# A change to a kernel

A Trainium2 kernel in raw Bass. Each change is traced through the code before it is run; then its result is given, and at the end why.

## The inputs

From the reference program:

~~~python
kernel_name = 'mk_lm_tower_d1_tok_ids768_r4_43e9fb'
~~~

The reference program's inputs, by name, type and shape:

~~~text
x: int32 [64, 128]
L0_tok_weight: float32 [50257, 192]
L0_attn_gate1: float32 []
L0_attn_in_proj_w: float32 [1030, 192]
L0_attn_conv_w: float32 [640, 4]
L0_attn_conv_b: float32 [640]
L0_attn_dt_bias: float32 [6]
L0_attn_A_log: float32 [6]
L0_attn_D: float32 [6]
L0_attn_norm_w: float32 [384]
L0_attn_out_proj_w: float32 [192, 384]
L0_ffn_Wsc: float32 [192, 4]
L0_ffn_bsc: float32 [4]
L0_ffn_W1c: float32 [4, 192, 768]
L0_ffn_b1c: float32 [4, 768]
L0_ffn_W2c: float32 [4, 768, 192]
L0_ffn_b2c: float32 [4, 192]
L0_ffn_Wsu: float32 [192, 4]
L0_ffn_bsu: float32 [4]
L0_ffn_W1u: float32 [4, 192, 768]
L0_ffn_b1u: float32 [4, 768]
L0_ffn_W2u: float32 [4, 768, 192]
L0_ffn_b2u: float32 [4, 192]
~~~

## The kernel

This version passes the check below. Parts that the changes do not touch are left out, as marked.

~~~python
from contextlib import ExitStack
import concourse.bass as bass
from concourse import mybir
F32 = mybir.dt.float32
I32 = mybir.dt.int32
BF16 = mybir.dt.bfloat16
ALU = mybir.AluOpType
ACT = mybir.ActivationFunctionType
AX = mybir.AxisListType
ds = bass.ds
P = 128
SEQS, L = 64, 128
NT = SEQS * L
# ... lines 14 to 27 left out
CAP = NT // NE
# ... lines 29 to 33 left out
TL = UT * P
TT = tuple((n // TL + NE + 1) // 2 for n in (NT, NT - CAP))
LEAST = (NT // (2 * TL), 1)
# ... lines 37 to 42 left out
PER = 4
EARLY = 8
FIRST = 2
# ... lines 46 to 63 left out
def wait(eng, sem, value):
    if not (isinstance(value, int) and value <= 0):
        eng.wait_ge(sem, value)
def wait_apart(eng, sem, value, marks):
    if not (isinstance(value, int) and value <= 0):
        eng.wait_ge(sem, value)
        if not isinstance(value, int):
            eng.sem_inc(marks, 1)
class Chain:
    def __init__(self, eng, sem, turn, steps):
        self.eng, self.sem, self.base, self.steps, self.n = eng, sem, turn * steps, steps, 0
    def __call__(self, ins, marks=None):
        self.n += 1
        ins.then_inc(self.sem, 1)
        if marks is None:
            self.eng.wait_ge(self.sem, self.base + self.n)
        else:
            wait_apart(self.eng, self.sem, self.base + self.n, marks)
# ... lines 82 to 84 left out
    def join(self, to=None):
        self.eng.wait_ge(self.sem, self.base + (self.n if to is None else to))
# ... lines 87 to 104 left out
def pipeline(body, turns=LAST_SSD + 1):
    for t in range(turns):
        body(t, *groups(t))
def build(nc, A, out):
    with ExitStack() as ctx:
# ... lines 110 to 138 left out
        turn_of = [sb(f"turn_of{m}", [1, 2, 2 * TT[m] + 2], I32) for m in range(2)]
# ... lines 140 to 142 left out
        trow = sb("trow", [1, 4, 2 * TT[0] + 2])
        slot_u = sb("slot_u", [P, SEQS], I32)
        iota = sb("iota", [1, 2 * TT[0] + 2])
# ... lines 146 to 185 left out
        st2, mv2 = sb("st2", [P, GS, 6], c=a), sb("mv2", [P, GS, 2], c=a)
        rstd2, shift2, minus2, var2 = (sb(n, [P, GS], c=a) for n in ("rstd2", "shift2", "minus2", "var2"))
        dl, el, pk = (sb(n, [P, 2 * GS, 2, NE], c=a) for n in ("dl", "el", "pk"))
        oh = sb("oh", [P, 2 * GS, 2, NE], c=a)
        m8, e8, s8 = (sb(n, [P, 2 * GS, 2], c=a) for n in ("m8", "e8", "s8"))
        dst = sb("dst", [P, 2 * GS, NE], c=a)
        dest = sb("dest", [P, 2 * GS], c=a)
        desti = sb("desti", [P, 2, 2 * GS], I32, c=a)
        a.close()
        ids, ids_s = sb("ids", [P, 2, UT, LINE], I32), sb("ids_s", [P, 2, UT, LINE], I32)
        xg = sb("xg", [P, 2, UT, 2 * D])
        w1a_t, w1b_t = sb("w1a_t", [P, 2, F]), sb("w1b_t", [P, 2, FH])
        fx_a, fx_b = sb("fx_a", [P, TL]), sb("fx_b", [P, TL])
        ht = sb("ht", [P, 2, FC, TL])
        osb, res = sb("osb", [P, 2, UT, D]), sb("res", [P, 2, UT, D])
        og = sb("og", [P, 2, UT, D])
        key, cmp_, eqk = sb("key", [P, NE, SEQS]), sb("cmp_", [P, NE, SEQS]), sb("eqk", [P, NE, SEQS])
        scn, tmp = sb("scn", [P, NE, SEQS]), sb("tmp", [P, NE, SEQS])
        thr, cand, tot, step, need = (sb(n, [P, NE]) for n in ("thr", "cand", "tot", "step", "need"))
        base, won, got, lost, above_n = (sb(n, [P, NE]) for n in ("base", "won", "got", "lost", "above_n"))
        cnt_s = sb("cnt_s", [P, NE], BF16)
        zero = sb("zero", [P, SEQS])
        drop = sb("drop", [P, SEQS])
        slotf = sb("slotf", [P, SEQS])
        NC = NE * SEQS + NE
        cnt_a, cnt_b, ones_b, lt_b = (sb(n, [P, w], BF16) for n, w in (("cnt_a", NC), ("cnt_b", NC), ("ones_b", P), ("lt_b", P)))
        w1a_u = sb("w1a_u", [P, NE * F])
        w1b_u = sb("w1b_u", [P, NE * FH])
        w2s_u = sb("w2s_u", [P, NE * FC * D])
        b1s_u, b2s_u = sb("b1s_u", [P, NE * FC]), sb("b2s_u", [P, NE * D])
        tp, mm0, mm1, sg0, sg1, cx, yb, misc = (bank(n) for n in ("tp", "mm0", "mm1", "sg0", "sg1", "cx", "yb", "misc"))
        mm = [mm0, mm1]
        def tile_bank(g, m):
            return (mm0, mm1, sg0, sg1, cx, yb, mm0, mm1)[m] if g == 0 else mm[m % 2]
        hid, outp = ((mm0, mm1), (sg0, sg1)), (cx, yb)
        PFC, OUTC = 0, 128
        s_ids, s_wa, s_wc, s_wu, s_fill = sem("token_ids"), sem("weights_a"), sem("weights_c"), sem("weights_u"), sem("lists_filled")
        s_clear = sem("fill_values")
        s_const, s_prep, s_pe_, s_sig = sem("constants"), sem("prepared"), sem("exp_a_log"), sem("exp_gate")
        s_idx, s_q, s_rd = sem("gather_index"), sem("quant_scale"), sem("rounded")
        s_gath = [sem(f"gathered{p}") for p in range(2)]
        s_vr = sem("var1_s")
        s_ve, s_rstd, s_rs1, s_xn, s_hx = sem("stats1"), sem("rstd1_s"), sem("norm1_s"), sem("xn_s"), sem("hx_s")
        s_tr1, s_xt = sem("transposed1"), sem("xt_s")
        s_mm, s_ci, s_cv, s_xbc, s_z = sem("projected"), sem("conv_started"), sem("conv_done"), sem("xbc_s"), sem("z_s")
        s_zc = sem("z_copied")
        s_nr2 = sem("norm2_s")
        s_dab, s_u, s_dt = sem("dt_abs"), sem("dt_exp"), sem("dt_s")
        s_side, s_sdc, s_sdt = sem("side_products"), sem("side_copied"), sem("side_transposed")
        s_ct, s_rows, s_sg, s_e, s_cx, s_xd, s_m, s_yp, s_yd, s_y2 = (sem(n) for n in (
            "step_sums", "step_sum_rows", "seg_sums", "decays", "cb_and_x", "xd_s", "mixed", "y_product", "y_read", "y_gated"))
        s_sq, s_sd, s_rs, s_o, s_h1, s_ve2, s_rstd2, s_xn2 = (sem(n) for n in (
            "y_squared", "side_values", "rms", "out_product", "h1_s", "stats2", "rstd2_s", "xn2_s"))
        s_d, s_el, s_oh, s_pf, s_dest = (sem(n) for n in (
            "logits", "router_exp", "one_hot", "prefixes", "dest_s"))
        s_st = [sem(f"stored{p}") for p in range(2)]
        s_sc = [sem(f"listed{p}") for p in range(2)]
        c_pool = sem("pool_chain")
        ch = {n: sem(f"chain_{n}") for n in STEPS}
        s_cmp, s_cnt, s_tab, s_slot = sem("compared"), sem("counted"), sem("tiles_listed"), sem("slots_found")
        s_su = [sem(f"listed_u{p}") for p in range(2)]
        s_dts, s_free = sem("dt_values"), sem("stage_a_done")
        s_early = sem("early_units_listed")
        marks_dve, marks_pe, marks_pool, marks_act, marks_sp = (
            sem(f"marks_{n}") for n in ("dve", "pe", "pool", "act", "sp"))
        c_setup, c_find = sem("chain_setup"), sem("chain_lists")
        block = ctx.enter_context(nc.Block())
        hr_by_seq = hr_dram[0:NT, :].rearrange("(b l) c -> l b c", l=L)
        s_mean, s_wot, s_wots, s_fused, s_wy = (sem(n) for n in (
            "route_means", "w_out_transposed", "w_out_turned", "route_fused", "route_weights"))
        s_xw, s_lg = sem("route_from_x"), sem("route_values")
        n_wa = 16 * 21
        n_w = 16 * (2 + 4 * NE)
        f_w, f_t, f_x, f_m1, f_ge, f_m2, f_r, f_o = (sem(n) for n in (
            "unit_weights", "unit_transposed", "unit_x", "unit_hidden_product", "unit_gelu", "tile_out_product",
            "unit_rest", "tile_out"))
        f_id, f_is, f_g, f_og, f_s = ([sem(f"{n}{v}") for v in range(2)] for n in (
            "unit_ids", "unit_ids_kept", "unit_gathered", "unit_out_gathered", "unit_scattered"))
        def turn_count(eng, m):
            return LEAST[m] + eng.value_load(turns_n[m][0:1, 0:1], min_val=0, max_val=TT[m] - LEAST[m])
# ... lines 266 to 276 stand in the diff
                return m, i, 0
            if m == 1 and isinstance(i, int) and i == 0:
                m, i = 0, before
            return m, i - 1, (v - lag) % 2
        def load_biases(eng, to, names, done):
            for dst_, name in zip(to, names):
                eng.dma_start(dst_[:, :], A[name]).then_inc(done, 16)
        def load_expert(eng, e, to, names, done):
            w1a_, w1b_, w2_ = to
            w1, w2 = (A[n] for n in names)
            eng.dma_start(w1a_[:, ds(e * F, F)], w1[ds(e, 1), 0:P, :].rearrange("e p f -> p (e f)")).then_inc(done, 16)
            for n in range(2):
                eng.dma_start(w1b_[n * DB:(n + 1) * DB, ds(e * FH, FH)],
                              w1[ds(e, 1), P:D, n * FH:(n + 1) * FH].rearrange("e p f -> p (e f)")).then_inc(done, 16)
            eng.dma_start(w2_[:, ds(e * FC * D, FC * D)].rearrange("p (c n) -> p c n", c=FC),
                          w2[ds(e, 1), :, :].rearrange("e (c p) n -> p (e c) n", p=P)).then_inc(done, 16)
        def experts_sp(sp, store):
            def lists_ready(m):
                sp.wait_ge(s_tab, m + 1)
                if m == 0:
                    sp.wait_ge(s_fill, 80)
                    for p in range(2):
                        sp.wait_ge(s_sc[p], listed(p, BATCHES))
                else:
                    for p in range(2):
                        sp.wait_ge(s_su[p], 16 * (LIST_V[p] * LIST_T + (1 - p) * (SEQS - sum(LIST_V) * LIST_T)))
            def load_ids(to, m, i, v, done):
                row = sp.value_load(turn_of[m][0:1, 0, ds(2 * i + v, 1)], min_val=0, max_val=NLIST - TL)
                rows = (list_c, list_u)[m][ds(row, TL), :].rearrange("(p t) o -> p t o", t=UT)
                sp.dma_start(to[:, v, :, :], rows).then_inc(done, 16)
            before = [0]
            def body(m, i, v, turn_):
                wait_apart(sp, f_g[v], 16 * UT * turn_, marks_sp)
                load_ids(ids, m, i, v, f_id[v])
                if not (isinstance(turn_, int) and turn_ < 1):
                    wait_apart(sp, f_s[v], 16 * UT * (turn_ - 1), marks_sp)
                    bm, bi, bv = unit_back(m, i, v, before[0], 2)
                    load_ids(ids_s, bm, bi, bv, f_is[v])
            sp.wait_ge(s_early, 1)
            sp.wait_ge(s_fill, 80)
            for p in range(2):
                sp.wait_ge(s_sc[p], listed(p, KNOWN))
            sp.wait_ge(s_mm, (XT + ZT) * NG)
            turn(0, 0, 0, body)
            store(LAST_SSD, *groups(LAST_SSD))
            store(NG + 2, *groups(NG + 2))
            turn(0, 1, 1, body)
            store(NG + 3, *groups(NG + 3))
            for i in range(FIRST, EARLY // 2):
                turn(0, i, i, body)
            lists_ready(0)
            before[0] = turns(sp, 0, EARLY // 2, 0, body)
            lists_ready(1)
            turn(1, 0, before[0], body)
            n = turns(sp, 1, 1, before[0], body)
            for v in range(2):
                wait_apart(sp, f_s[v], 16 * UT * (before[0] + n - 1), marks_sp)
                load_ids(ids_s, 1, n - 1, v, f_is[v])
        @block.sync
        def _(sp):
            sp.dma_start(xids[:, :], A["x_t"]).then_inc(s_ids, 16)
            for dst_, src in (
                (win_a[:, :], A["w_in"][0:P, :]), (win_b[0:DB, :], A["w_in"][P:D, :]), (win_b[DB:P, :], A["w_in"][P:D, :]),
                (cw[:, :, :], A["conv_w"].rearrange("(m p) k -> p m k", p=P)),
                (cb[:, :], A["conv_b"]),
                (nega[:, :], A["a_log"]), (dskip[:, :], A["d_skip"]),
                (nw[:, :], A["norm_w"]), (gate[:, :], A["gate"]),
                (wo[:, :, :], A["w_out"].rearrange("(m p) n -> p m n", p=P)),
                (wr_a[:, :], A["w_route"][0:P, :]), (wr_b[:, :], A["w_route"][P:D, :]),
                (wd_a[:, :], A["w_dt"][0:P, :]), (wd_b[:, :], A["w_dt"][P:D, :]),
                (wq[:, :], A["w_sq"]), (side_c[:, :], A["side_c"]), (b_route[:, :], A["b_route"]),
                (seg_c[:, :, :], A["seg_c"].rearrange("p (k n) -> p k n", k=2)),
                (w4[:, :], A["w4"]), (iota[:, :], A["iota"]), (base_e[:, :], A["base_e"]),
            ):
                sp.dma_start(dst_, src).then_inc(s_wa, 16)
            sp.wait_ge(s_clear, 1)
            sp.dma_start(hr_dram[NT:NT + P, :], zrow[:, :]).then_inc(s_fill, 16)
            sp.wait_ge(s_xn, 1)
            load_biases(sp, (b1s, b2s), ("b1c", "b2c"), s_wc)
            for e in range(NE):
# ... lines 357 to 365 left out
            def body(t, g1, g2, g3, g4, g5):
                if g5 is not None:
                    sp.wait_ge(s_xn2, g5 + 1)
                    if g2 is not None:
                        sp.wait_ge(s_ci, XT * g2 + 5)
                    sp.dma_start(hr_by_seq[:, GS * g5:GS * (g5 + 1), :], hr[:, g5 % 2, :, :]).then_inc(s_st[g5 % 2], 16)
            pipeline(body, LAST_SSD)
            experts_sp(sp, body)
        @block.gpsimd
        def _(pool):
# ... lines 376 to 421 left out
            def body(t, g1, g2, g3, g4, g5):
# ... lines 423 to 445 left out
                    nc.gpsimd.tensor_tensor(rs[:, :], sd[:, slot, :, MSR], neghalf[:, :], ALU.pow).then_inc(s_rs, 1)
                def route_y():
                    if g4 is None:
                        return
                    to = lgt[:, (g4 + 1) % RING, :, :]
                    pool.wait_ge(s_rs, g4 + 1)
                    route_link(nc.gpsimd.tensor_tensor(yw[:, :, :], sd[:, slot, :, R8:R8 + 2 * NE], by_row(rs[:, :]), ALU.mult))
                    pool.wait_ge(s_xw, g4 + 1)
                    route_link(nc.gpsimd.tensor_tensor(yw[:, :, :], yw[:, :, :], to, ALU.add))
                def route():
                    if g4 is None:
                        return
                    to = lgt[:, (g4 + 1) % RING, :, :]
                    route_link(nc.gpsimd.tensor_tensor(yw[:, :, :], yw[:, :, :], by_row(rstd2[:, :]), ALU.mult))
                    route_link(nc.gpsimd.tensor_tensor(to, yw[:, :, :], b_route[:, :].unsqueeze(1).broadcast_to([P, GS, 2 * NE]),
                                                       ALU.add))
                    route_link.end()
                    pool.sem_inc(s_lg, 1)
                def norm2():
                    if g4 is None:
                        return
                    pool.wait_ge(s_ve2, g4 + 1)
                    nc.gpsimd.tensor_tensor(rstd2[:, :], var2[:, :], neghalf[:, :], ALU.pow).then_inc(s_rstd2, 1)
                    pool.wait_ge(s_rstd2, g4 + 1)
                    nc.gpsimd.tensor_tensor(shift2[:, :], minus2[:, :], rstd2[:, :], ALU.mult).then_inc(s_nr2, 1)
                    route()
                def list_tokens(part=None):
                    of, g = listed_turn(t)
                    if of is None:
                        return
                    b, first = of
                    n, p = GS * (g + 1 - first), b % 2
                    if g == 0:
                        pool.wait_ge(s_fill, 80)
                    pool.wait_ge(s_dest, CREDIT + b + 1)
                    for j in range(n) if part is None else range(part * n // 2, (part + 1) * n // 2):
                        nc.gpsimd.indirect_dma_start(
                            out=list_c[:, :], out_offset=bass.IndirectOffsetOnAxis(ap=desti[:, p, j:j + 1], axis=0),
                            in_=tok[:, GS * first + j, :], in_offset=None).then_inc(s_sc[p], 16)
                if t > LAST_SSD:
                    return rms, route_y, norm2, list_tokens
                if t == LAST_SSD:
                    for p in range(2):
                        pool.wait_ge(s_st[p], CREDIT + 16 * (KNOWN - p))
                    pool.wait_ge(s_mm, (XT + ZT) * NG)
                    for v in range(2):
                        gather_unit(0, 0, v, 0)
                    gate_y(0)
                    gate_y(1)
                    rms()
                    route_y()
                    gate_y(2)
                    gate_y(3)
                    norm2()
                    list_tokens()
                    return
                gate_y(0)
                list_tokens(0)
                rms()
                gate_y(1)
                if t + 2 < NG:
                    gather(t + 2)
                route_x()
                route_y()
                gate_y(2)
                norm2()
                list_tokens(1)
                gate_y(3)
                if t + 1 < NG:
                    norm1(t + 1)
            def list_columns(p, columns):
                for c in columns:
                    nc.gpsimd.indirect_dma_start(
                        out=list_u[:, :], out_offset=bass.IndirectOffsetOnAxis(ap=slot_u[:, c:c + 1], axis=0),
                        in_=tok[:, c, :], in_offset=None,
                        bounds_check=NE * LIST - 1, oob_is_err=False).then_inc(s_su[p], 16)
            def list_dropped(i, p):
                c0 = i * sum(LIST_V) + p * LIST_V[0]
                list_columns(p, range(c0, c0 + LIST_V[p]))
            before = [0]
            def gather_unit(m, i, v, turn_):
                unit = 2 * turn_ + v
                wait_apart(pool, f_id[v], 16 * (turn_ + 1), marks_pool)
                if m == 0 or isinstance(i, int):
                    wait_apart(pool, f_r, unit - 1, marks_pool)
                wait_apart(pool, f_t, unit - 1, marks_pool)
                rows = hr_dram[0:KNOWN_ROWS, :] if isinstance(unit, int) and unit < EARLY else hr_dram[:, :]
                for t in range(UT):
                    nc.gpsimd.indirect_dma_start(
                        out=xg[:, v, t, :], out_offset=None, in_=rows,
                        in_offset=bass.IndirectOffsetOnAxis(ap=ids[:, v, t, 0:1], axis=0)).then_inc(f_g[v], 16)
            def gather_out(v, turn_):
                wait_apart(pool, f_is[v], 16 * (turn_ + 1), marks_pool)
                wait_apart(pool, f_r, 2 * turn_ + v - 1, marks_pool)
                for t in range(UT):
                    nc.gpsimd.indirect_dma_start(
                        out=og[:, v, t, :], out_offset=None, in_=out_rows,
                        in_offset=bass.IndirectOffsetOnAxis(ap=ids_s[:, v, t, 0:1], axis=0),
                        bounds_check=NT - 1, oob_is_err=False).then_inc(f_og[v], 16)
            def scatter_unit(v, turn_):
                wait_apart(pool, f_is[v], 16 * (turn_ + 1), marks_pool)
                for t in range(UT):
                    wait_apart(pool, f_o, UT * (2 * turn_ + v) + t + 1, marks_pool)
                    nc.gpsimd.indirect_dma_start(
                        out=out_rows, out_offset=bass.IndirectOffsetOnAxis(ap=ids_s[:, v, t, 0:1], axis=0),
                        in_=osb[:, v, t, :], in_offset=None, bounds_check=NT - 1, oob_is_err=False).then_inc(f_s[v], 16)
            def common_landed():
                for v in range(2):
                    wait_apart(pool, f_s[v], 16 * UT * before[0], marks_pool)
            def unit_body(m, i, v, turn_):
                gather_unit(m, i, v, turn_)
                back = turn_ - 2 + v
                if not (isinstance(back, int) and back < 0):
                    scatter_unit(1 - v, back)
            def listing(m, i, v, turn_):
                unit_body(m, i, v, turn_)
                list_dropped(i - LISTING, v)
            for g in range(2):
                gather(g)
            nc.gpsimd.iota(tok[:, :, :], pattern=[[L, SEQS], [0, LINE]], base=0, channel_multiplier=1)
            nc.gpsimd.memset(zrow[:, :], 0.0)
            norm1(0)
            nc.gpsimd.memset(fill[:, :], DUMMY).then_inc(s_clear, 1)
            pool.wait_ge(s_clear, 1)
            pipeline(body)
            rms, route_y, norm2, list_tokens = body(NG + 2, *groups(NG + 2))
            rms()
            route_y()
            unit_body(0, 1, 0, 1)
            norm2()
            gather_unit(0, 1, 1, 1)
            list_tokens()
            scatter_unit(0, 0)
            _, _, _, list_tokens = body(NG + 3, *groups(NG + 3))
            unit_body(0, 2, 0, 2)
            list_tokens()
            unit_body(0, 2, 1, 2)
            turn(0, 3, 3, unit_body)
            for p in range(2):
                wait_apart(pool, s_st[p], CREDIT + 16 * (NG // 2), marks_pool)
            with pool.Fori(4, LISTING) as i:
                turn(0, i, i, unit_body)
            unit_body(0, LISTING, 0, LISTING)
            wait_apart(pool, s_slot, 1, marks_pool)
            list_dropped(0, 0)
            list_columns(0, range(LIST_T * sum(LIST_V), SEQS))
            listing(0, LISTING, 1, LISTING)
            for i in range(LISTING + 1, LISTING + LIST_T):
                turn(0, i, i, listing)
            before[0] = turns(pool, 0, LISTING + LIST_T, 0, unit_body)
# ... lines 596 to 610 stand in the diff
            for v in range(2):
                gather_out(v, n - 1)
            for v in range(2):
                scatter_unit(v, n - 1)
            for v in range(2):
                wait_apart(pool, f_s[v], 16 * UT * n, marks_pool)
        @block.scalar
        def _(act):
            act.wait_ge(s_const, 1)
            nc.scalar.activation(rows_t[:, 0:1], ones[:, 0:1], ACT.Exp)
            def rounded(g):
                act.wait_ge(s_q, g + 1)
                wait(act, s_hx, g)
                for j in range(GS):
                    last = nc.scalar.activation(h0[:, j, :], gath[:, g % 2, j, :], ACT.Identity, bias=magic[:, 0:1],
                                                scale=q1[:, 2, j:j + 1])
                last.then_inc(s_rd, 1)
            def body(t, g1, g2, g3, g4, g5):
                def decays(j):
                    if g3 is None:
                        return
                    act.wait_ge(s_sg, GS * g3 + j + 1)
                    wait(act, s_m, GS * g3 + j - 1)
                    for n, bank_ in enumerate((sg0, sg1)):
                        last = nc.scalar.activation(dec[:, j % 2, HPB * n:HPB * (n + 1), :],
                                                    bank_[:, 0:HPB * P].rearrange("p (h s) -> p h s", h=HPB), ACT.Exp)
                    last.then_inc(s_e, 1)
                def start(m):
                    if g2 is None:
                        return
                    p = g2 % 2
                    if m == 0:
                        wait(act, s_yd, GS * (g2 - 1))
                    elif m == XT:
                        wait(act, s_y2, GS * (g2 - 1))
                    act.wait_ge(s_mm, (XT + ZT) * g2 + m + 1)
                    if m < XT:
                        nc.scalar.activation(xbc[:, p, m, :], tile_bank(g2, m)[:, :], ACT.Identity, bias=cb[:, m:m + 1],
                                             scale=cw[:, m, TAPS - 1:TAPS]).then_inc(s_ci, 1)
                    elif m == XT:
                        nc.scalar.copy(zs[:, p, m - XT, :], tile_bank(g2, m)[:, :]).then_inc(s_zc, 1)
                    else:
                        nc.scalar.activation(zs[:, p, m - XT, :], tile_bank(g2, m)[:, :], ACT.Silu).then_inc(s_zc, 1)
                def silus():
                    if g2 is None:
                        return
                    p = g2 % 2
                    act.wait_ge(s_cv, XT * (g2 + 1))
                    nc.scalar.activation(xbc[:, p, :, :], xbc[:, p, :, :], ACT.Silu).then_inc(s_xbc, 1)
                    act.wait_ge(s_zc, ZT * g2 + 1)
                    nc.scalar.activation(zs[:, p, 0, :], zs[:, p, 0, :], ACT.Silu).then_inc(s_z, 1)
                def sum_rows():
                    if g2 is None:
                        return
                    act.wait_ge(s_ct, g2 + 1)
                    sums_ = sg1[:, HPB * P:(HPB + 1) * P]
                    nc.scalar.activation(rows_t[:, :], sums_, ACT.Identity, bias=seg_c[:, 1, 6:7], scale=seg_c[:, 0, 6:7])
                    for n in range(2 * HPB):
                        last = nc.scalar.activation(rows_s[:, n // HPB, n % HPB, :], sums_, ACT.Identity,
                                                    bias=seg_c[:, 1, n:n + 1], scale=seg_c[:, 0, n:n + 1])
                    last.then_inc(s_rows, 1)
                def normed():
                    if g1 is None:
                        return
                    act.wait_ge(s_rs1, g1 + 1)
                    wait(act, s_tr1, 2 * g1)
                    for j in range(GS):
                        last = nc.scalar.activation(xn[:, j, :], h0[:, j, :], ACT.Identity, bias=shift1[:, g1 % 2, j:j + 1],
                                                    scale=rstd1[:, g1 % 2, j:j + 1])
                    last.then_inc(s_xn, 1)
                def with_rest():
                    if g1 is None:
                        return
                    wait(act, s_h1, 2 * (g1 - 3))
                    for j in range(GS):
                        last = nc.scalar.activation(hx[:, g1 % 4, j, :], h0[:, j, :], ACT.Identity,
                                                    bias=shift1[:, g1 % 2, j:j + 1], scale=more1[:, g1 % 2, j:j + 1])
                    last.then_inc(s_hx, 1)
                def normed2():
                    if g5 is None:
# ... lines 691 to 725 left out
                def exp_logits():
                    if batch(g5) is None:
                        return
                    b, first = batch(g5)
                    n = GS * (g5 + 1 - first)
# ... lines 731 to 780 left out
            pipeline(body)
# ... lines 782 to 792 left out
            def unit_body(m, i, v, turn_):
                unit = 2 * turn_ + v
                if not (isinstance(unit, int) and unit < 1):
# ... lines 796 to 799 left out
            normed2, squares, copy_side, exp_logits = body(NG + 2, *groups(NG + 2))
# ... lines 801 to 807 left out
            normed2, _, _, exp_logits = body(NG + 3, *groups(NG + 3))
# ... lines 809 to 813 left out
            turn(0, 2, 2, unit_body)
            turn(0, 3, 3, unit_body)
# ... lines 816 to 821 left out
            with act.Fori(4, NE + 4) as i:
                turn(0, i, i, unit_body)
# ... lines 824 to 827 left out
            turn(1, 0, before[0], unit_body)
# ... lines 829 to 831 left out
        def _(pe):
# ... lines 833 to 854 left out
            def body(t, g1, g2, g3, g4, g5):
# ... lines 856 to 920 left out
                def project(m):
# ... lines 922 to 928 left out
                    elif g2 == 0:
                        wait(pe, s_cv, m - 5)
                    elif m - 2 < XT:
# ... lines 932 to 967 left out
                def prefixes():
# ... lines 969 to 971 left out
                    b, first = of
                    n = GS * (g + 1 - first)
# ... lines 974 to 1037 left out
            pipeline(body)
# ... lines 1039 to 1041 left out
            def hidden_product(m, v, unit, between):
                def whole(c, first):
                    for n in range(2):
                        last = mmul(hid[n][c // 2][:, c % 2 * TL:(c % 2 + 1) * TL], w1a_t[:, v, (3 * n + c) * P:(3 * n + c + 1) * P],
                                    fx_a[:, :], start=first, stop=not first)
                    return last
                def halves(c, first):
                    for n in range(2):
                        r = slice(n * DB, (n + 1) * DB)
                        last = mmul(hid[n][c // 2][:, c % 2 * TL:(c % 2 + 1) * TL], w1b_t[r, v, c * P:(c + 1) * P],
                                    fx_b[r, :], start=first, stop=not first)
# ... lines 1053 to 1082 left out
            def unit_body(m, i, v, turn_, counts=(None,) * PER):
# ... lines 1084 to 1086 left out
                out = not (isinstance(unit, int) and unit < 2)
# ... lines 1088 to 1090 left out
                if not (isinstance(unit, int) and unit < 1):
# ... lines 1092 to 1113 left out
            side, side_back, out_product, prefixes = body(NG + 2, *groups(NG + 2))
# ... lines 1115 to 1127 left out
            _, _, _, prefixes = body(NG + 3, *groups(NG + 3))
# ... lines 1129 to 1131 left out
            turn(0, FIRST, FIRST, searching)
            turn(0, FIRST + 1, FIRST + 1, searching)
            pe.wait_ge(s_tab, 1)
            for i in range(FIRST + 2, SEARCHED):
                turn(0, i, i, searching)
# ... lines 1137 to 1139 left out
            turn(1, 0, before[0], unit_body)
# ... lines 1141 to 1147 left out
        def _(dve):
# ... lines 1149 to 1201 left out
            def body(t, g1, g2, g3, g4, g5):
# ... lines 1203 to 1347 left out
                def places():
# ... lines 1349 to 1351 left out
                    b, first = of
                    n, p, link = GS * (g + 1 - first), b % 2, Chain(dve, ch["place"], b, STEPS["place"])
# ... lines 1354 to 1427 left out
            def turn_table(m, counts):
# ... lines 1429 to 1442 left out
                at = slice(EARLY if m == 0 else 0, 2 * TT[m] + 2)
# ... lines 1444 to 1462 left out
                ts(turns_n[m][:, :], lst[:, 0, 0:1], MAGIC, float(LEAST[m]), ALU.subtract, ALU.subtract).then_inc(s_tab, 1)
# ... lines 1464 to 1545 left out
                tt(cnt(cnt_a), scn[:, :, :], eqk[:, :, :], ALU.subtract).then_inc(s_cmp, 1)
            def dropped():
                dve.wait_ge(s_cnt, BITS + 1)
                step_on(tt(tmp[:, :, :], counts, eb(need), ALU.is_lt))
                step_on(tt(tmp[:, :, :], tmp[:, :, :], eqk[:, :, :], ALU.mult))
                step_on(tt(tmp[:, :, :], tmp[:, :, :], cmp_[:, :, :], ALU.add))
                step_on(ts(tmp[:, :, :], tmp[:, :, :], -1.0, 1.0, ALU.mult, ALU.add))
                step_on(tt(tmp[:, :, :], tmp[:, :, :], by_e(ohc), ALU.mult))
                step_on(v.tensor_reduce(drop[:, :], tmp[:, :, :].rearrange("p e b -> p b e"), AX.X, ALU.add))
                step_on(tt(cmp_[:, :, :], by_e(ohu), drop[:, :].unsqueeze(1).broadcast_to([P, NE, SEQS]), ALU.mult))
                for e in range(NE):
                    last = v.tensor_tensor_scan(out=scn[:, e, :], data0=cmp_[:, e, :], data1=zero[:, :],
                                                initial=float(e * LIST // P), op0=ALU.add, op1=ALU.add)
                step_on(last)
                v.tensor_copy(cnt_a[:, NE * SEQS:NC], scn[:, :, SEQS - 1])
                v.tensor_copy(cnt(cnt_b), cmp_[:, :, :])
                tt(cnt(cnt_a), scn[:, :, :], cmp_[:, :, :], ALU.subtract).then_inc(s_cmp, 1)
            def slots():
                dve.wait_ge(s_cnt, BITS + RANKS)
                step_on(tt(tmp[:, :, :], counts, cmp_[:, :, :], ALU.mult))
                step_on(v.tensor_reduce(slotf[:, :], tmp[:, :, :].rearrange("p e b -> p b e"), AX.X, ALU.add))
                step_on(ts(drop[:, :], drop[:, :], -NO_SLOT, NO_SLOT, ALU.mult, ALU.add))
                step_on(tt(slotf[:, :], slotf[:, :], drop[:, :], ALU.add))
                v.tensor_copy(slot_u[:, :], slotf[:, :]).then_inc(s_slot, 1)
            def rest(m, i, v, turn_):
                e = dve.value_load(turn_of[m][0:1, 1, ds(2 * i + v, 1)], min_val=0, max_val=NE - 1)
                if m == 0:
                    dve.wait_ge(f_g[v], 16 * UT * (turn_ + 1))
                else:
                    dve.wait_ge(f_og[v], 16 * UT * (i + 1))
                wait_apart(dve, f_o, UT * (2 * turn_ + v - 1), marks_dve)
                tt(res[:, v, :, :], xg[:, v, :, 0:D] if m == 0 else og[:, v, :, :],
                   (b2s, b2s_u)[m][:, ds(e * D, D)].unsqueeze(1).broadcast_to([P, UT, D]), ALU.add).then_inc(f_r, 1)
            def finish_tile(v, turn_, t):
                unit = 2 * turn_ + v
                if t == 0:
                    wait(dve, f_s[v], 16 * UT * turn_)
                    dve.wait_ge(f_r, unit + 1)
                dve.wait_ge(f_m2, UT * unit + t + 1)
                tt(osb[:, v, t, :], outp[t][:, 0:D], res[:, v, t, :], ALU.add).then_inc(f_o, 1)
            def finish_tiles(v, turn_):
                for t in range(UT):
                    finish_tile(v, turn_, t)
            def common(m, i, v, turn_):
                finish_tiles(v, turn_ - 1)
                unit_weights(m, i if v == 0 else i + 1, 1 - v, 2 * turn_ + v + 1)
                rest(m, i, v, turn_)
            def rest_before(i, v):
                rest(0, i - 1 + v, 1 - v, i - 1 + v)
            def weights_after(i, v):
                unit_weights(0, i + v, 1 - v, 2 * i + v + 1)
            def searching(i, v):
                first = PER * (2 * (i - FIRST) + v - 1)
                search(first)
                if first > 0:
                    rest_before(i, v)
                search(first + 1)
                weights_after(i, v)
                search(first + 2)
                finish_tile(v, i - 1, 0)
                search(first + 3)
                finish_tile(v, i - 1, 1)
            def found(i, v):
                search(BITS - 2)
                rest_before(i, v)
                threshold()
                weights_after(i, v)
                finish_tiles(v, i - 1)
            def ranked(i, v):
                rest_before(i, v)
                dropped()
                weights_after(i, v)
                finish_tile(v, i - 1, 0)
                slots()
                finish_tile(v, i - 1, 1)
            def tabled(i, v):
                rest_before(i, v)
                weights_after(i, v)
                turn_table(1, misc[0:1, NE * SEQS:NC])
                finish_tiles(v, i - 1)
                rest(0, i, v, i)
            def unique(m, i, v, turn_):
                unit = 2 * turn_ + v
                first = v == 0 and isinstance(i, int)
                if first:
                    wait_apart(dve, f_w, unit + 1, marks_dve)
                    unit_weights(m, i, v, unit)
                finish_tiles(v, turn_ - 1)
                unit_weights(m, i if v == 0 else i + 1, 1 - v, unit + 1)
                if not first:
                    rest(m, i - 1 + v, 1 - v, turn_ - 1 + v)
            pipeline(body)
            unit_weights(0, 0, 1, 1)
            rest(0, 0, 0, 0)
            side_read, logits, residual, stats2, pick, places = body(NG + 2, *groups(NG + 2))
            side_read()
            logits()
            rest(0, 0, 1, 0)
            residual(0)
            residual(1)
            stats2()
            pick()
            unit_weights(0, 1, 0, 2)
            finish_tiles(0, 0)
            places()
            rest(0, 1, 0, 1)
            unit_weights(0, 1, 1, 3)
            _, logits, _, _, pick, places = body(NG + 3, *groups(NG + 3))
            logits()
            pick()
            finish_tiles(1, 0)
            rest(0, 1, 1, 1)
            unit_weights(0, FIRST, 0, 4)
            places()
            dve.wait_ge(s_dest, CREDIT + BATCHES)
            dve.sem_inc(s_free, 1)
            v.memset(cnt_a[:, :], 0.0)
            v.memset(cnt_b[:, :], 0.0)
            v.memset(ones_b[:, :], 1.0)
            v.tensor_copy(lt_b[:, :], lt[:, :])
            v.memset(zero[:, :], 0.0)
            v.memset(og[:, :, :, :], 0.0)
            v.memset(step[:, :], 0.5)
            v.memset(thr[:, :], LEAST_KEY)
            v.memset(above_n[:, :], 0.0)
            v.memset(cand[:, :], LEAST_KEY + 0.5)
            v.memset(base[:, :], LEAST_KEY + 0.25)
            step_on(tt(key[:, :, :], by_e(ohc), confb, ALU.mult))
            step_on(stt(out=key[:, :, :], in0=by_e(ohc), scalar=1.0, in1=key[:, :, :], op0=ALU.subtract, op1=ALU.add))
            step_on(tt(cmp_[:, :, :], key[:, :, :], eb(cand), ALU.is_ge))
            row_counts().then_inc(s_cmp, 1)
            finish_tiles(0, 1)
            unit_weights(0, FIRST, 1, 5)
            rest(0, FIRST, 0, FIRST)
            turn_table(0, None)
            dve.wait_ge(s_tab, 1)
            searching(FIRST, 1)
            for i in range(FIRST + 1, FIRST + 3):
                for v_ in range(2):
                    searching(i, v_)
            searching(FIRST + 3, 0)
            found(FIRST + 3, 1)
            ranked(FIRST + 4, 0)
            tabled(FIRST + 4, 1)
            before[0] = turns(dve, 0, SEARCHED, 0, common)
            dve.wait_ge(s_tab, 2)
            dve.wait_ge(s_wu, n_w)
            turn(1, 0, before[0], unique)
            n = turns(dve, 1, 1, before[0], unique)
            finish_tiles(0, before[0] + n - 1)
            rest(1, n - 1, 1, before[0] + n - 1)
            finish_tiles(1, before[0] + n - 1)
_INS = ["x_t", "table", "w_in", "conv_w", "conv_b", "a_log", "d_skip", "norm_w", "gate", "w_out",
        "w_route", "w_dt", "w_sq", "side_c", "b_route", "seg_c", "w4", "iota", "base_e", "w1c", "w2c", "b1c", "b2c", "w1u", "w2u", "b1u", "b2u"]
def kernel(x, L0_tok_weight, L0_attn_gate1, L0_attn_in_proj_w, L0_attn_conv_w, L0_attn_conv_b, L0_attn_dt_bias,
           L0_attn_A_log, L0_attn_D, L0_attn_norm_w, L0_attn_out_proj_w, L0_ffn_Wsc, L0_ffn_bsc, L0_ffn_W1c, L0_ffn_b1c,
           L0_ffn_W2c, L0_ffn_b2c, L0_ffn_Wsu, L0_ffn_bsu, L0_ffn_W1u, L0_ffn_b1u, L0_ffn_W2u, L0_ffn_b2u):
    import numpy as np
    import concourse.bacc as bacc
    from concourse.bass_utils import run_bass_kernel_spmd as run
    def rows(v):
        return np.broadcast_to(np.asarray(v).reshape(1, -1), (P, np.asarray(v).size))
    def zeros(shape):
        return np.zeros(shape, np.float32)
    def columns(*parts):
        return np.concatenate([block for _, block in parts], axis=1)
    def sum_rows():
# ... lines 1713 to 1720 left out
    a = {
# ... lines 1722 to 1737 left out
        "iota": np.arange(2 * TT[0] + 2, dtype=np.float32).reshape(1, 2 * TT[0] + 2),
# ... lines 1739 to 1752 left out
~~~

## The check

Each version is built for the chip and then run in the instruction-level simulator with its race detector on. The run must end, and the outputs must be finite and agree with the reference within bounds. A version can fail by a data race, a semaphore race, a deadlock, NaN or inf, wrong values, a read of memory that it has not written, or a refusal by the build. The simulator fills memory that was never written with NaN and refuses most reads of bytes that still belong to an earlier tile.

## Change 1, to the kernel above

~~~diff
--- before.py
+++ after.py
@@ -266,11 +266,17 @@
         def turn(m, i, turn_, body):
             for v in range(2):
                 body(m, i, v, turn_)
+        def further(eng, m, i, n, body):
+            if i < LEAST[m]:
+                body(i)
+                further(eng, m, i + 1, n, body)
+            elif i < TT[m]:
+                with eng.If(n > i):
+                    body(i)
+                    further(eng, m, i + 1, n, body)
         def turns(eng, m, start, before, body):
             n = turn_count(eng, m)
-            with eng.Fori(start, TT[m]) as i:
-                with eng.If(i < n):
-                    turn(m, i, i if m == 0 else i + before, body)
+            further(eng, m, start, n, lambda i: turn(m, i, i if m == 0 else i + before, body))
             return n
         def unit_back(m, i, v, before, lag):
             if lag == 1 and v == 1:
@@ -596,15 +602,15 @@
             pool.wait_ge(s_tab, 2)
             turn(1, 0, before[0], unit_body)
             n1 = turn_count(pool, 1)
-            with pool.Fori(1, TT[1]) as i:
-                with pool.If(i < n1):
-                    gather_unit(1, i, 0, i + before[0])
-                    scatter_unit(1, i + before[0] - 2)
-                    common_landed()
-                    gather_out(0, i + before[0] - 1)
-                    gather_unit(1, i, 1, i + before[0])
-                    gather_out(1, i + before[0] - 1)
-                    scatter_unit(0, i + before[0] - 1)
+            def unique_turn(i):
+                gather_unit(1, i, 0, i + before[0])
+                scatter_unit(1, i + before[0] - 2)
+                common_landed()
+                gather_out(0, i + before[0] - 1)
+                gather_unit(1, i, 1, i + before[0])
+                gather_out(1, i + before[0] - 1)
+                scatter_unit(0, i + before[0] - 1)
+            further(pool, 1, 1, n1, unique_turn)
             n = before[0] + n1
             scatter_unit(1, n - 2)
             common_landed()
~~~

### Trace

1. The diff, in order.
   - Hunk 1 adds `further(eng, m, i, n, body)`. Trips with `i < LEAST[m]` are emitted with no condition, and later trips sit in nested `eng.If(n > i)` up to `TT[m]`.
   - `turns` drops `eng.Fori(start, TT[m])` with `eng.If(i < n)` and calls `further`. This alters all engines that call it. The bodies touch `f_id`, `f_g`, `f_is`, `f_s`, `f_r`, `f_og`, `f_w`, `f_o` and `f_m2`.
   - Hunk 2 turns the pool's own `m == 1` loop into `unique_turn(i)`, run by `further(pool, 1, 1, n1, unique_turn)`. The seven calls inside keep their order. They touch `xg`, `og`, `osb`, `ids` and `ids_s`.

2. The kind of `i`. Before the change, `i` in these loops was the register value of `Fori`. Now it is a Python int. For `m == 0`, `turn_` becomes an int as well. For `m == 1`, `turn_ = i + before[0]`, and `before[0]` is the value returned by `turn_count`, so `turn_` stays a runtime value while `i` is an int. Any line that tests `isinstance(i, int)` may therefore emit different code.

3. Trip coverage. `NT = 8192`, and `LEAST[0] = NT // (2 * TL)`. `turn_count` gives `LEAST[m]` plus a value of at least 0, so trips below `LEAST[m]` always ran before and run unconditionally now. A trip at or above it runs iff `n > i`, and since the condition is monotone in `i`, nesting drops no trip. For `m == 1`, `LEAST[1] = 1` and the start is 1, so the first trip is already under `If(n > 1)`. The same set of trips runs.

4. `m == 0` bodies. Does an int take a different branch? In `gather_unit`, `if m == 0 or isinstance(i, int)` is true either way. `unit < EARLY`, with EARLY = 8, could select `KNOWN_ROWS`. The SP starts at 4, so its units are at least 8, and the pool's general loop starts after `LISTING`, which follows `Fori(4, LISTING)`. The early branch is not taken. `back = turn_ - 2 + v` is at least 0. `wait_apart` with a positive int value only omits the `sem_inc(marks, 1)`. `common` on DVE tests nothing about `i` in the printed lines. These places close.

5. SP for `m == 1`. `unit_back(m, i, v, before, 2)` tests `isinstance(i, int) and i == 0`. Trips start at 1, so the result is `m, i - 1, v` with `(v - 2) % 2 = v`, the same as for the register form. In `body`, `turn_` is a runtime value, so `not (isinstance(turn_, int) and turn_ < 1)` stays true. Closed.

6. Pool for `m == 1`: the line is `if m == 0 or isinstance(i, int): wait_apart(pool, f_r, unit - 1, marks_pool)`. With the register `i` it was absent from the loop. With `i = 1` it is emitted. Let b = `before[0]`. In `unique_turn(1)` the first call is `gather_unit(1, 1, 0, 1 + b)`, with unit = 2b + 2, so it waits for `f_r >= 2b + 1`.

7. Who can bring `f_r` to 2b + 1? `rest` increments `f_r` once per unit. The common units 0 to 2b - 1 give 2b. The next increment is `rest(1, 0, 0, b)`, issued by `unique(1, 0, 1, b)`. It begins with `dve.wait_ge(f_og[v], 16 * UT * (i + 1))`, that is `f_og[0] >= 16 * UT`.

8. Who increments `f_og[0]`? Only `gather_out(0, ...)` does. Its first call is `gather_out(0, i + before[0] - 1)` at `i = 1`, two calls and one `common_landed()` below `gather_unit(1, 1, 0, ...)` in the same pool stream. The pool sits at the `f_r` wait before it issues that gather, and DVE sits at the `f_og[0]` wait before it increments `f_r`. Could another line fill `f_og` earlier? `turn(1, 0, before[0], unit_body)` on the pool calls `gather_unit` and `scatter_unit` only. No printed line does. The cycle holds at the first conditional trip.

9. Was the turn-0 call subject to the same wait? There `i = 0` was already an int: `gather_unit(1, 0, 0, b)` waits for 2b - 1 and `gather_unit(1, 0, 1, b)` for 2b, both supplied by common units without any `f_og`. Those are satisfiable, so the trouble starts only at `i = 1`.

10. DVE for `m == 1`, independently. `unique` has `first = v == 0 and isinstance(i, int)`. Formerly this held for turn 0 alone; now it holds for every `v == 0`. At `i = 1, v = 0` two things change.
    - It emits an added `wait_apart(dve, f_w, unit + 1, marks_dve)` and a repeated `unit_weights(m, i, v, unit)`.
    - It skips `rest(m, 0, 1, b)`, guarded by `if not first`.

    Counting `f_r`: 2b after common, and 2b + 1 after `unique(1, 0, 1, b)`. `unique(1, 1, 0, b + 1)` adds none. `unique(1, 1, 1, b + 1)` then starts with `finish_tiles(1, b)`, which waits for `f_r >= 2b + 2`. Its own `rest(1, 1, 0, b + 1)` comes after that wait. DVE would stop itself here even if step 8 did not exist. The body of `unit_weights` is left out, so the effect of its repetition is not settled.

11. Do these trips run at all? They need `n1 > 1`, more than two unique units. Unique units are per-expert lists of dropped tokens in tiles of `TL`, with up to `NE` experts getting at least one unit each. Tokens above `CAP = NT // NE` per common expert are dropped out of 8192, and any spread over more than two unique experts makes `n1 >= 2`. The exact table lines are left out. If `n1` were 1, no `further` body would run for `m == 1`, and the final `rest(1, n - 1, 1, ...)` would still give the full count.

12. Weighing. Common trips and SP indices hold. Two faults stop progress at the first further unique turn: the pool's `f_r` wait against DVE's `f_og[0]` wait, and DVE's missing `f_r` increment. Both are fixed by program order, not by timing, so neither depends on the schedule once `n1 > 1`. No wrong data would reach an output before the stop. The forecast is a hang; a pass remains only if the drawn inputs need a single unique turn.

Verdict before the run: it deadlocks (chance of passing: 5 in 100).

### Result

The version deadlocked.

~~~text
DeadlockException: Deadlock detected!
simulate(): machine quiescent with 16 timeline(s) still parked — deadlock:
  Core 0: PL waits for DVE, DVE waits for PL.
  The program has branches, so an instruction said to be still to come may never run.
  Core 0: PL is stuck at I-4449 (EventSemaphore, just before kernel.py:540): unit_rest (Sem205) is 34 and must be >= 35. DVE I-25138 (TensorTensor, kernel.py:1583) would add 1, but comes 2 instructions after I-25137, where DVE is stuck; 14 more instructions would add to it.
  Core 0: DVE is stuck at I-25137 (EventSemaphore, just before kernel.py:1583): unit_out_gathered0 (Sem213) 
~~~

## Trying a fix

Steps 6 to 8 found this cycle: PL waits for `unit_rest` 35 with 34 present, so b is 17; DVE stands at `unit_out_gathered0`, where the message is cut. Step 10 gives the same slip in `unique`. Both tests must mean turn 0, not any Python int.

~~~diff
--- before.py
+++ after.py
@@ -533,5 +533,5 @@
                 unit = 2 * turn_ + v
                 wait_apart(pool, f_id[v], 16 * (turn_ + 1), marks_pool)
-                if m == 0 or isinstance(i, int):
+                if m == 0 or (isinstance(i, int) and i == 0):
                     wait_apart(pool, f_r, unit - 1, marks_pool)
                 wait_apart(pool, f_t, unit - 1, marks_pool)
@@ -1633,5 +1633,5 @@
             def unique(m, i, v, turn_):
                 unit = 2 * turn_ + v
-                first = v == 0 and isinstance(i, int)
+                first = v == 0 and isinstance(i, int) and i == 0
                 if first:
                     wait_apart(dve, f_w, unit + 1, marks_dve)
~~~

Later unique turns again omit the pool's `f_r` wait, and DVE again calls `rest(m, i - 1 + v, 1 - v, ...)` for both values of `v`, so `f_r` reaches 2b + 2 before `finish_tiles(1, b)` needs it. The nested conditions stay. The remaining risk is a similar type test in the left-out `unit_weights` or in the PE and ACT bodies, or a fault hidden behind this stop. The printed counts otherwise match the passing version, so a pass is likely. Chance of passing: 83 in 100.

The patched version passed the check.

The pass confirms that both conditions together let the program end. It does not test either hunk alone, and the patched version was not run on a chip. The patch cures the fault: the Pool's extra wait and DVE's skipped `rest` are confined to turn 0 again, while the unrolled turns and nested conditions of the change stay. It gives up no part of it. The forecast's worry about left-out bodies did not show in this run.

## Why change 1 failed

An increment must be reachable without the wait that it is to satisfy. The type tests stood for turn 0 only while later turns had a `Fori` register as `i`; that protected both lines. Omitting the Pool's wait later is safe: for `m == 1`, `rest` reads `og`, not `xg`, and the `f_t` wait stays. The Trainium skill on debugging hangs lists unsatisfiable semaphore waits, so a chip would hang too (not run).

The trace in hindsight. The trace's forecast of a hang was right. Steps 6 to 8 decided it, and the message bears out both waits.

Step 7's "It begins with" is inexact: `rest` has a `value_load` before that wait. Step 8's "two calls and one `common_landed()` below" is loosely put: between the two stand one `scatter_unit` and one `common_landed()`.

Step 11 rested on left-out table lines, and "any spread over more than two unique experts makes `n1 >= 2`" was a guess. The stop settles that turn 1 ran. Step 4 closed the common bodies although the scalar and tensor ones are left out.

Step 10's second fault recounts correctly: `f_r` would stay at 2b + 1 against a wait for 2b + 2. The failing run did not reach it, and the patched version does not have it.

To carry over. When a runtime loop becomes unrolled Python trips, evaluate every `isinstance(i, int)` test in the bodies again for every unrolled trip, and check whether each newly emitted wait, or each increment it now skips, leaves the semaphore counts reachable in program order.
